# A first raw-engine version of the two-layer graph network, with decay weights built as bf16 exponent bits and hand-written semaphores on all five engines

A Trainium2 kernel in raw Bass, reviewed for correctness before it was run.

## The reference

~~~python
import numpy as np
import jax
import jax.numpy as jnp
def _softmax(x, axis=-1):
    return jax.nn.softmax(x, axis=axis)
def _gelu(x):
    return jax.nn.gelu(x, approximate=True)
def _silu(x):
    return jax.nn.silu(x)
def _sigmoid(x):
    return jax.nn.sigmoid(x)
def _layernorm(x, axis=-1, eps=1e-05):
    m = jnp.mean(x, axis=axis, keepdims=True)
    v = jnp.var(x, axis=axis, keepdims=True)
    return (x - m) / jnp.sqrt(v + eps)
def _scatter_add(tgt, idx, src, axis=0):
    return tgt.at[idx].add(src)
def _segment_sum(src, seg, n):
    return jax.ops.segment_sum(src, seg, n)
kernel_name = 'mk_adj_resnorm_d2_adj_r2_de5e19'
def setup_inputs(seed: int=0):
    np.random.seed(seed)
    _w = jnp.asarray
    def _rec_inputs():
        import jax
        import jax.numpy as jnp
        _gk = jax.random.key(seed)
        x = -9.806e-05 + 1 * jax.random.normal(jax.random.fold_in(_gk, 1), (2048, 64), jnp.float32)
        _a = jax.random.bernoulli(jax.random.fold_in(_gk, 2), 0.000976562, (2048, 2048))
        _af = _a.astype(jnp.float32)
        adj = _af
        return (x, adj)
    x, adj = _rec_inputs()
    def _L0_gnn_setup():
        import jax, jax.numpy as jnp
        import numpy as np
        N, D_IN, D_OUT = (4096, 64, 64)
        MAX_NEIGH = 100
        DECAY = 0.5
        key = jax.random.key(seed)
        k1, k2, k3, k4 = jax.random.split(key, 4)
        stdv = 1.0 / np.sqrt(D_OUT)
        inputs = {'input': jax.random.normal(k1, (N, D_IN), dtype=jnp.float32), 'adj': jax.random.randint(k2, (N, N), 0, 2).astype(jnp.float32), 'weight': jax.random.uniform(k3, (D_IN, D_OUT), minval=-stdv, maxval=stdv, dtype=jnp.float32), 'bias': jax.random.uniform(k4, (D_OUT,), minval=-stdv, maxval=stdv, dtype=jnp.float32)}
        return inputs
    _L0_gnn_all = _L0_gnn_setup()
    _L0_gnn_in = {k: v for k, v in _L0_gnn_all.items() if k in ('weight', 'bias')}
    del _L0_gnn_all
    def _L1_gnn_setup():
        import jax, jax.numpy as jnp
        import numpy as np
        N, D_IN, D_OUT = (8192, 64, 64)
        AVG_DEG = 32.0
        L2_EPS = 1e-12
        key = jax.random.key(seed)
        kx, ka, kw, kb = jax.random.split(key, 4)
        X = jax.random.normal(kx, (N, D_IN), dtype=jnp.float32)
        adj = (jax.random.uniform(ka, (N, N)) < AVG_DEG / N).astype(jnp.float32)
        bound = 1.0 / np.sqrt(2 * D_IN)
        W = jax.random.uniform(kw, (2 * D_IN, D_OUT), dtype=jnp.float32, minval=-bound, maxval=bound)
        b = jax.random.uniform(kb, (D_OUT,), dtype=jnp.float32, minval=-bound, maxval=bound)
        return {'X': X, 'adj': adj, 'W': W, 'b': b}
    _L1_gnn_all = _L1_gnn_setup()
    _L1_gnn_in = {k: v for k, v in _L1_gnn_all.items() if k in ('W', 'b')}
    del _L1_gnn_all
    return {'x': x, 'adj': adj, 'L0_gnn_weight': _L0_gnn_in['weight'], 'L0_gnn_bias': _L0_gnn_in['bias'], 'L1_gnn_W': _L1_gnn_in['W'], 'L1_gnn_b': _L1_gnn_in['b']}
def reference(x, adj, L0_gnn_weight, L0_gnn_bias, L1_gnn_W, L1_gnn_b):
    import jax
    import jax.numpy as jnp
    def _L0_gnn_ref(input, adj, weight, bias):
        import jax, jax.numpy as jnp
        import numpy as np
        N, D_IN, D_OUT = (4096, 64, 64)
        MAX_NEIGH = 100
        DECAY = 0.5
        support = input @ weight
        mask = (adj != 0).astype(support.dtype)
        rank = jnp.cumsum(mask, axis=1)
        deg = rank[:, -1:]
        k = jnp.minimum(deg, float(MAX_NEIGH))
        pos = rank - (deg - k)
        w = mask * jnp.where(pos > 0, DECAY ** (k - pos), 0.0)
        out = w @ support + bias
        return out
    def _L1_gnn_ref(X, adj, W, b):
        import jax, jax.numpy as jnp
        import numpy as np
        N, D_IN, D_OUT = (8192, 64, 64)
        AVG_DEG = 32.0
        L2_EPS = 1e-12
        deg = jnp.clip(jnp.sum(adj, axis=1, keepdims=True) + 1.0, 1.0, None)
        h_neigh = (adj @ X + X) / deg
        concat = jnp.concatenate([X, h_neigh], axis=1)
        z = concat @ W + b
        out = jax.nn.relu(z)
        norm = jnp.linalg.norm(out, axis=1, keepdims=True)
        return out / jnp.maximum(norm, L2_EPS)
    x = _layernorm(x + _L0_gnn_ref(x, adj, L0_gnn_weight, L0_gnn_bias), axis=-1)
    x = _layernorm(x + _L1_gnn_ref(x, adj, L1_gnn_W, L1_gnn_b), axis=-1)
    return x
_drawn_inputs = setup_inputs
def setup_inputs(seed=0):
    import zlib
    import numpy as np
    out = dict(_drawn_inputs(seed))
    spreads = {}
    factors = {'L1_gnn_b': 3.942}
    for name, (base, spread) in spreads.items():
        noise = np.random.default_rng([zlib.crc32(name.encode()), seed]).standard_normal(out[name].shape)
        drawn = base * np.exp(spread * noise) if base else spread * noise
        out[name] = jnp.asarray(drawn.astype(out[name].dtype))
    for name, factor in factors.items():
        out[name] = (out[name] * factor).astype(out[name].dtype)
    return out
~~~

## The kernel

A first version; none has passed the check yet.

The kernel reads the adjacency once, transposes it on the PE into a resident bf16 `adjT`, and uses that copy for both layers. Layer 0 accumulates suffix edge counts as multiples of 128 in PSUM, so that a Relu written as int16 yields the bf16 power-of-two weights directly; the 2^27 offset is folded into the support matrix. Support and the y half of the layer-1 products are split into three bf16 parts to keep fp32 accuracy. A degree column rides along in the second aggregation, and layer-0 finishing work is placed between the adjacency copies of the second pair of row chunks.

~~~python
from contextlib import ExitStack
import concourse.bass as bass
from concourse import mybir
P = 128
N, D = 2048, 64
NB = N // P
PARTS = 3
PD = PARTS * D
CH = 512
RT = CH // P
PAIRS = N // (2 * CH)
QB = 4
UNITS = 2 * NB // QB
RING = 8
TS = 256
NEIGH = 100
EXP1 = 128
LN_EPS = 1e-5
SS_MIN = 1e-24
SUP_SCALE = 2.0 ** (127 - NEIGH)
ALU = mybir.AluOpType
ACT = mybir.ActivationFunctionType
AX_X = mybir.AxisListType.X
F32 = mybir.dt.float32
BF16 = mybir.dt.bfloat16
I16 = mybir.dt.int16
def build(nc, x, adj, w0, b0, w1, b1, out):
    with ExitStack() as ctx:
        def sb(name, shape, dt):
            return ctx.enter_context(nc.sbuf_tensor(name, shape, dt))
        def psum(name, shape, dt):
            return ctx.enter_context(nc.psum_tensor(name, shape, dt))
        def sem(name):
            return ctx.enter_context(nc.semaphore(name))
        stage = sb("stage", [P, RING, RT, QB * P], F32)
        adjT = sb("adjT", [P, NB, N], BF16)
        wts = sb("wts", [P, 2, 2, CH], BF16)
        xs = sb("xs", [P, NB, D], F32)
        xb = sb("xb", [P, NB, D], F32)
        xT = sb("xT", [P, NB // 2, P], F32)
        sup32 = sb("sup32", [P, NB, D], F32)
        sup = sb("sup", [P, NB, PD], BF16)
        x1 = sb("x1", [P, NB, D], F32)
        x1T = sb("x1T", [P, NB // 2, P], F32)
        yu = sb("yu", [P, NB, 2, D], F32)
        ysp = sb("ysp", [P, NB, PD + 2], BF16)
        suffix = sb("suffix", [P, P], BF16)
        rest = sb("rest", [P, P], BF16)
        ident16 = sb("ident16", [P, P], BF16)
        ident32 = sb("ident32", [P, P], F32)
        wd0 = sb("wd0", [P, 2, D], F32)
        wd1 = sb("wd1", [P, 2, 2, D], F32)
        b0row = sb("b0row", [P, D], F32)
        b1row = sb("b1row", [P, D], F32)
        t0 = sb("t0", [P, RT, D], F32)
        t1 = sb("t1", [P, RT, D], F32)
        t2 = sb("t2", [P, RT, D], F32)
        col = sb("col", [P, 8, RT], F32)
        outs = sb("outs", [P, NB, D], F32)
        acc = psum("acc", [P, 2 * RT, TS], F32)
        tmp = psum("tmp", [P, 2, CH], F32)
        cnt = psum("cnt", [P, 2, CH], F32)
        x_loaded = sem("x_loaded")
        par_loaded = sem("par_loaded")
        adj_loaded = [sem(f"adj_loaded{i}") for i in range(RING)]
        zeroed = sem("zeroed")
        consts = sem("consts")
        tmp_full = sem("tmp_full")
        tmp_read = sem("tmp_read")
        cnt_done = [sem(f"cnt_done{i}") for i in range(2)]
        w_ready = [sem(f"w_ready{i}") for i in range(2)]
        w_used = [sem(f"w_used{i}") for i in range(2)]
        sup_ready = sem("sup_ready")
        acc_read = sem("acc_read")
        x1_ready = sem("x1_ready")
        y_ready = sem("y_ready")
        agg_done = sem("agg_done")
        agg_read = sem("agg_read")
        chain = sem("chain")
        to_act = sem("to_act")
        from_act = sem("from_act")
        out_ready = sem("out_ready")
        stored = sem("stored")
        X_FILLS = 4
        groups = [(p, 7 - k, c) for p in range(PAIRS) for k in range(NB // 2) for c in range(2)]
        fills = [("x", h) for h in range(2)] + [("sup", h) for h in range(2)]
        Y0_AT = 6
        for i, g in enumerate(groups):
            if i == 2 * (NB // 2) + Y0_AT:
                fills += [("x1T", 0), ("x1T", 1), ("yu", 0), ("yu", 1)]
            fills.append(("adj", g))
        fills += [("x1T", 2), ("x1T", 3), ("yu", 2), ("yu", 3)]
        number = {f: i for i, f in enumerate(fills)}
        def unit(p, bp, c):
            return p * UNITS + (NB // QB - 1 - bp // 2) * 2 + c
        def nth(p, b):
            return p * NB + NB - 1 - b
        x_v = x.rearrange("(t p) d -> p t d", p=P)
        out_v = out.rearrange("(t p) d -> p t d", p=P)
        adj_v = adj.rearrange("(c r p) (q n) -> c q p r n", r=RT, p=P, n=QB * P)
        block = ctx.enter_context(nc.Block())
        @block.sync
        def _(sp):
            sp.dma_start(xs[:, :, :], x_v).then_inc(x_loaded, 16)
            for p in range(PAIRS):
                for q in range(NB // QB):
                    for c in range(2):
                        u = p * UNITS + 2 * q + c
                        if u >= RING:
                            v = u - RING
                            old = (v // UNITS, 2 * (NB // QB - 1 - v % UNITS // 2), v % 2)
                            sp.wait_ge(tmp_full, number[("adj", old)] + 1)
                        sp.dma_start(stage[:, u % RING, :, :],
                                     adj_v[2 * p + c, NB // QB - 1 - q]).then_inc(adj_loaded[u % RING], 16)
            for g in range(NB // RT):
                sp.wait_ge(out_ready, g + 1)
                sp.dma_start(out_v[:, g * RT:(g + 1) * RT, :],
                             outs[:, g * RT:(g + 1) * RT, :]).then_inc(stored, 16)
            sp.wait_ge(stored, 16 * (NB // RT))
        @block.gpsimd
        def _(pool):
            nc.gpsimd.memset(suffix[:], -float(EXP1)).then_inc(zeroed, 1)
            nc.gpsimd.memset(rest[:], -float(EXP1)).then_inc(zeroed, 1)
            nc.gpsimd.memset(ident16[:], 0.0).then_inc(zeroed, 1)
            nc.gpsimd.memset(ident32[:], 0.0).then_inc(zeroed, 1)
            nc.gpsimd.memset(wd0[:], 0.0).then_inc(zeroed, 1)
            nc.gpsimd.memset(wd1[:], 0.0).then_inc(zeroed, 1)
            nc.gpsimd.memset(ysp[:, :, PD:PD + 2], 1.0).then_inc(zeroed, 1)
            pool.wait_ge(zeroed, 7)
            def select(t, op, fill, s=1):
                return nc.gpsimd.affine_select(out=t[:, :], in_=t[:, :], compare_op=op, fill=fill, base=0,
                                               pattern=[[-s, P]], channel_multiplier=s)
            select(ident32, ALU.not_equal, 1.0).then_inc(consts, 1)
            select(ident16, ALU.not_equal, 1.0).then_inc(consts, 1)
            select(suffix, ALU.is_ge, 0.0).then_inc(consts, 1)
            select(rest, ALU.is_ge, 0.0, -1).then_inc(consts, 1)
            pool.wait_ge(consts, 4)
            select(suffix, ALU.not_equal, float(EXP1 * NEIGH)).then_inc(consts, 1)
            select(rest, ALU.not_equal, -float(EXP1 * (NEIGH + 1))).then_inc(consts, 1)
        @block.scalar
        def _(act):
            act.wait_ge(zeroed, 7)
            for h in range(2):
                act.dma_start(wd0[h * D:(h + 1) * D, h, :], w0).then_inc(par_loaded, 16)
                act.dma_start(wd1[h * D:(h + 1) * D, h, 0, :], w1[D:2 * D, :]).then_inc(par_loaded, 16)
                act.dma_start(wd1[h * D:(h + 1) * D, h, 1, :], w1[0:D, :]).then_inc(par_loaded, 16)
            act.dma_start(b0row[:, :], b0.partition_broadcast(P)).then_inc(par_loaded, 16)
            act.dma_start(b1row[:, :], b1.partition_broadcast(P)).then_inc(par_loaded, 16)
            def root(n):
                act.wait_ge(to_act, n + 1)
                nc.scalar.activation(col[:, 1, :], col[:, 0, :], ACT.Sqrt).then_inc(from_act, 1)
            for p in range(PAIRS):
                for b in reversed(range(NB)):
                    for c in range(2):
                        n = nth(p, b)
                        act.wait_ge(cnt_done[c], n + 1)
                        if n >= 2:
                            act.wait_ge(w_used[c], n - 1)
                        nc.scalar.activation(wts[:, c, b % 2, :].bitcast(I16), cnt[:, c, :],
                                             ACT.Relu).then_inc(w_ready[c], 1)
                    if p == 1 and b in (15, 14):
                        root(15 - b)
            root(2)
            root(3)
            for g in range(NB // RT):
                root(4 + 2 * g)
                root(5 + 2 * g)
        @block.vector
        def _(dve):
            steps = [0]
            def link(ins):
                steps[0] += 1
                ins.then_inc(chain, 1)
                dve.wait_ge(chain, steps[0])
            roots = [0]
            def tmp_bank(f):
                n = number[f]
                dve.wait_ge(tmp_full, n + 1)
                return tmp[:, n % 2, :]
            def split(src, dst, work):
                link(nc.vector.tensor_copy(dst[:, :, 0:D], src))
                link(nc.vector.tensor_tensor(work, src, dst[:, :, 0:D], ALU.subtract))
                link(nc.vector.tensor_copy(dst[:, :, D:2 * D], work))
                return nc.vector.tensor_tensor(dst[:, :, 2 * D:3 * D], work, dst[:, :, D:2 * D], ALU.subtract)
            def spread(v):
                return v.unsqueeze(2).to_broadcast([P, RT, D])
            def newton_root():
                to = roots[0]
                roots[0] += 1
                dve.wait_ge(from_act, to + 1)
                link(nc.vector.reciprocal(col[:, 2, :], col[:, 1, :]))
                link(nc.vector.tensor_tensor(col[:, 2, :], col[:, 2, :], col[:, 0, :], ALU.mult))
                link(nc.vector.tensor_tensor(col[:, 2, :], col[:, 2, :], col[:, 1, :], ALU.add))
                link(nc.vector.tensor_scalar(col[:, 2, :], col[:, 2, :], 0.5, None, ALU.mult))
                link(nc.vector.reciprocal(col[:, 3, :], col[:, 2, :]))
            def layernorm(src, dst):
                link(nc.vector.reduce_sum(col[:, 4, :], src[:, :, :], AX_X))
                link(nc.vector.scalar_tensor_tensor(out=t2[:, :, :], in0=spread(col[:, 4, :]), scalar=-1.0 / D,
                                                    in1=src[:, :, :], op0=ALU.mult, op1=ALU.add))
                link(nc.vector.tensor_tensor(t1[:, :, :], t2[:, :, :], t2[:, :, :], ALU.mult))
                link(nc.vector.reduce_sum(col[:, 5, :], t1[:, :, :], AX_X))
                nc.vector.tensor_scalar(col[:, 0, :], col[:, 5, :], 1.0 / D, LN_EPS,
                                        ALU.mult, ALU.add).then_inc(to_act, 1)
                newton_root()
                return nc.vector.tensor_tensor(dst, t2[:, :, :], spread(col[:, 3, :]), ALU.mult)
            def finish_layer0(ch):
                c, t = ch % 2, ch * RT
                sums = acc[:, c * RT:(c + 1) * RT, 0:PD].rearrange("p t (k d) -> p t d k", k=PARTS)
                dve.wait_ge(w_used[c], (ch // 2 + 1) * NB)
                nc.vector.reduce_sum(t0[:, :, :], sums, AX_X).then_inc(acc_read, 1)
                dve.wait_ge(acc_read, ch + 1)
                link(nc.vector.tensor_tensor(t0[:, :, :], t0[:, :, :], xb[:, t:t + RT, :], ALU.add))
                layernorm(t0, x1[:, t:t + RT, :]).then_inc(x1_ready, 1)
            def x1_transposed(ch):
                bank = tmp_bank(("x1T", ch))
                nc.vector.tensor_copy(x1T[:, 2 * ch:2 * ch + 2, :],
                                      bank[:, 0:2 * P].rearrange("p (k n) -> p k n", k=2)).then_inc(tmp_read, 1)
            def layer1_products(ch):
                bank = tmp_bank(("yu", ch))
                t = ch * RT
                yv = yu[:, t:t + RT, :, :]
                nc.vector.tensor_copy(yv, bank.rearrange("p (t s d) -> p t s d", t=RT, s=2)).then_inc(tmp_read, 1)
                dve.wait_ge(tmp_read, number[("yu", ch)] + 1)
                split(yu[:, t:t + RT, 0, :], ysp[:, t:t + RT, :], t0[:, :, :]).then_inc(y_ready, 1)
                link(nc.vector.tensor_tensor(yu[:, t:t + RT, 1, :], yu[:, t:t + RT, 1, :],
                                             b1row[:, :].unsqueeze(1).to_broadcast([P, RT, D]), ALU.add))
            for h in range(2):
                bank = tmp_bank(("x", h))
                nc.vector.tensor_copy(xT[:, 4 * h:4 * h + 4, :],
                                      bank.rearrange("p (k n) -> p k n", k=4)).then_inc(tmp_read, 1)
            for h in range(2):
                bank = tmp_bank(("sup", h))
                nc.vector.tensor_scalar(sup32[:, 8 * h:8 * h + 8, :], bank.rearrange("p (t d) -> p t d", d=D),
                                        SUP_SCALE, None, ALU.mult).then_inc(tmp_read, 1)
            dve.wait_ge(tmp_read, X_FILLS)
            split(sup32[:, :, :], sup[:, :, :], xb[:, :, :]).then_inc(sup_ready, 1)
            dve.wait_ge(sup_ready, 1)
            dve.wait_ge(par_loaded, 16 * 8)
            dve.wait_ge(x_loaded, 16)
            link(nc.vector.tensor_tensor(xb[:, :, :], xs[:, :, :],
                                         b0row[:, :].unsqueeze(1).to_broadcast([P, NB, D]), ALU.add))
            for i, g in enumerate(groups):
                p, bp, c = g
                if i == 2 * (NB // 2) + 2:
                    finish_layer0(0)
                    finish_layer0(1)
                if i == 2 * (NB // 2) + Y0_AT:
                    x1_transposed(0)
                    x1_transposed(1)
                    layer1_products(0)
                    layer1_products(1)
                bank = tmp_bank(("adj", g))
                i0 = (2 * p + c) * CH
                nc.vector.tensor_copy(adjT[:, 2 * bp:2 * bp + 2, i0:i0 + CH],
                                      bank.bitcast(BF16).rearrange("p (k n) -> p k n", k=2)).then_inc(tmp_read, 1)
            finish_layer0(2)
            finish_layer0(3)
            x1_transposed(2)
            x1_transposed(3)
            layer1_products(2)
            layer1_products(3)
            for g in range(NB // RT):
                t = g * RT
                bank = acc[:, (g % 2) * RT:(g % 2 + 1) * RT, :]
                dve.wait_ge(agg_done, g + 1)
                nc.vector.tensor_scalar(col[:, 6, :], bank[:, :, PD], 1.0, 1.0, ALU.add, ALU.max).then_inc(agg_read, 1)
                nc.vector.reduce_sum(t0[:, :, :], bank[:, :, 0:PD].rearrange("p t (k d) -> p t d k", k=PARTS),
                                     AX_X).then_inc(agg_read, 1)
                dve.wait_ge(agg_read, 2 * (g + 1))
                link(nc.vector.reciprocal(col[:, 7, :], col[:, 6, :]))
                link(nc.vector.tensor_tensor(t0[:, :, :], t0[:, :, :], yu[:, t:t + RT, 0, :], ALU.add))
                link(nc.vector.tensor_tensor(t0[:, :, :], t0[:, :, :], spread(col[:, 7, :]), ALU.mult))
                link(nc.vector.tensor_tensor(t0[:, :, :], t0[:, :, :], yu[:, t:t + RT, 1, :], ALU.add))
                link(nc.vector.tensor_scalar(t0[:, :, :], t0[:, :, :], 0.0, None, ALU.max))
                link(nc.vector.tensor_tensor(t1[:, :, :], t0[:, :, :], t0[:, :, :], ALU.mult))
                link(nc.vector.reduce_sum(col[:, 5, :], t1[:, :, :], AX_X))
                nc.vector.tensor_scalar(col[:, 0, :], col[:, 5, :], SS_MIN, None, ALU.max).then_inc(to_act, 1)
                newton_root()
                link(nc.vector.tensor_tensor(t0[:, :, :], t0[:, :, :], spread(col[:, 3, :]), ALU.mult))
                link(nc.vector.tensor_tensor(t0[:, :, :], t0[:, :, :], x1[:, t:t + RT, :], ALU.add))
                layernorm(t0, outs[:, t:t + RT, :]).then_inc(out_ready, 1)
        @block.tensor
        def _(pe):
            def tmp_bank(f):
                n = number[f]
                if n >= 2:
                    pe.wait_ge(tmp_read, n - 1)
                return tmp[:, n % 2, :]
            def transpose_adj(i):
                p, bp, c = groups[i]
                u = unit(p, bp, c)
                pe.wait_ge(adj_loaded[u % RING], 16 * (u // RING + 1))
                bank = tmp_bank(("adj", groups[i])).bitcast(BF16)
                halves = stage[:, u % RING, :, :].bitcast(BF16)
                for k in range(2):
                    for r in range(RT):
                        j0 = ((2 * bp + k) % QB) * P
                        last = nc.tensor.transpose(bank[:, k * CH + r * P:k * CH + (r + 1) * P],
                                                   halves[:, r, 2 * j0 + 1:2 * (j0 + P):2], ident16[:, :])
                last.then_inc(tmp_full, 1)
            def count(p, b, c):
                n = nth(p, b)
                i0 = (2 * p + c) * CH
                if n >= 1:
                    pe.wait_ge(w_ready[c], n)
                pe.wait_ge(tmp_read, number[("adj", (p, b // 2, c))] + 1)
                if b < NB - 1:
                    nc.tensor.matmul(cnt[:, c, :], rest[:, :], adjT[:, b + 1, i0:i0 + CH], start=False, stop=False,
                                     skip_group_check=True)
                nc.tensor.matmul(cnt[:, c, :], suffix[:, :], adjT[:, b, i0:i0 + CH], start=(b == NB - 1), stop=True,
                                 skip_group_check=True).then_inc(cnt_done[c], 1)
            def weigh(p, b, c):
                n = nth(p, b)
                pe.wait_ge(w_ready[c], n + 1)
                if n == 0:
                    pe.wait_ge(sup_ready, 1)
                if b == NB - 1 and p > 0:
                    pe.wait_ge(acc_read, 2 * (p - 1) + c + 1)
                for r in range(RT):
                    last = nc.tensor.matmul(acc[:, c * RT + r, 0:PD], wts[:, c, b % 2, r * P:(r + 1) * P],
                                            sup[:, b, :], start=(b == NB - 1 and r % 2 == 0), stop=(b == 0),
                                            skip_group_check=True)
                last.then_inc(w_used[c], 1)
            def transpose_x1(ch):
                pe.wait_ge(x1_ready, ch + 1)
                bank = tmp_bank(("x1T", ch))
                for k in range(2):
                    last = nc.tensor.transpose(bank[:, k * P:(k + 1) * P],
                                               x1[:, ch * RT + 2 * k:ch * RT + 2 * k + 2, :].rearrange("p t d -> p (t d)"),
                                               ident32[:, :])
                last.then_inc(tmp_full, 1)
            def multiply_x1(ch):
                pe.wait_ge(tmp_read, number[("x1T", ch)] + 1)
                bank = tmp_bank(("yu", ch))
                for k in range(2):
                    last = nc.tensor.matmul(bank[:, k * TS:(k + 1) * TS], x1T[:, 2 * ch + k, :],
                                            wd1[:, :, :, :].rearrange("p t s d -> p (t s d)"), start=True, stop=True)
                last.then_inc(tmp_full, 1)
            pe.wait_ge(consts, 6)
            pe.wait_ge(x_loaded, 16)
            for h in range(2):
                bank = tmp[:, h, :]
                for k in range(4):
                    t = 8 * h + 2 * k
                    last = nc.tensor.transpose(bank[:, k * P:(k + 1) * P],
                                               xs[:, t:t + 2, :].rearrange("p t d -> p (t d)"), ident32[:, :])
                last.then_inc(tmp_full, 1)
            pe.wait_ge(par_loaded, 16 * 8)
            for h in range(2):
                bank = tmp_bank(("sup", h))
                for k in range(4):
                    last = nc.tensor.matmul(bank[:, k * P:(k + 1) * P], xT[:, 4 * h + k, :],
                                            wd0[:, :, :].rearrange("p t d -> p (t d)"), start=True, stop=True)
                last.then_inc(tmp_full, 1)
            transpose_adj(0)
            transpose_adj(1)
            i = 2
            before = None
            for p in range(PAIRS):
                for b in reversed(range(NB)):
                    count(p, b, 0)
                    if before:
                        weigh(*before, 0)
                    if i < len(groups):
                        if i == 2 * (NB // 2) + Y0_AT:
                            transpose_x1(0)
                            transpose_x1(1)
                            multiply_x1(0)
                            multiply_x1(1)
                        transpose_adj(i)
                        i += 1
                    count(p, b, 1)
                    if before:
                        weigh(*before, 1)
                    before = (p, b)
            weigh(*before, 0)
            weigh(*before, 1)
            for ch in (2, 3):
                transpose_x1(ch)
            for ch in (2, 3):
                multiply_x1(ch)
            pe.wait_ge(y_ready, 4)
            for g in range(NB // RT):
                if g >= 2:
                    pe.wait_ge(agg_read, 2 * (g - 1))
                for r in range(RT):
                    for b in range(NB):
                        t = g * RT + r
                        last = nc.tensor.matmul(acc[:, (g % 2) * RT + r, 0:PD + 1], adjT[:, b, t * P:(t + 1) * P],
                                                ysp[:, b, 0:PD + 1], start=(b == 0 and r % 2 == 0),
                                                stop=(b == NB - 1), skip_group_check=True)
                last.then_inc(agg_done, 1)
_INS = ['x', 'adj', 'L0_gnn_weight', 'L0_gnn_bias', 'L1_gnn_W', 'L1_gnn_b']
_OUTS = [((N, D), 'float32')]
def kernel(**inputs):
    import numpy as _np
    import concourse.bacc as _bacc
    from concourse import mybir as _mybir
    from concourse.bass_utils import run_bass_kernel_spmd as _run
    nc = _bacc.Bacc("TRN2", target_bir_lowering=False, num_devices=1)
    arrays, args = {}, []
    for name in _INS:
        a = _np.ascontiguousarray(inputs[name])
        arrays[f"in_{name}_dram"] = a
        args.append(nc.dram_tensor(f"in_{name}_dram", a.shape, _mybir.dt.from_np(a.dtype), kind="ExternalInput").ap())
    for i, (shape, dtype) in enumerate(_OUTS):
        dt = _mybir.dt.from_np(_np.dtype(dtype))
        args.append(nc.dram_tensor(f"out_{i}_dram", shape, dt, kind="ExternalOutput").ap())
    build(nc, *args)
    r = _run(nc, [arrays], core_ids=[0])
    return r.results[0]["out_0_dram"]
~~~

## The check

The check is the build for the chip, then a run in the instruction-level simulator with its race detector on. The run must end, and the outputs must be finite and agree with the reference within bounds. The ways it can end:

A. it passes
B. a data race: two accesses to the same memory (SBUF, PSUM or DRAM) that nothing orders, a PSUM bank conflict among them
C. a semaphore race: a wait that different increments can meet, or an increment or clear that is not ordered with a wait and can change what the wait sees
D. deadlock or hang: instructions wait on each other for ever, whether the build finds the cycle, the simulator stops, or the run times out
E. NaN or inf turns up in an output or on the way
F. wrong values: finite, but they differ from the reference by more than the check allows
G. a read of memory that was never written or still holds another tile's data, or an access out of bounds
H. the build refuses the kernel: no space, an operand or instruction that the hardware rules do not allow, or a check of the builder such as low-precision accumulation
I. the chip stops the program with an error

## The review, before the run

**Space.** SBUF adds up to about 190.9 KB per partition: `stage` and `adjT` take 64 KiB each and the rest about 60 KB. That fits. PSUM is exactly eight banks: `acc` four, `tmp` two, `cnt` two.

**Fill numbering of `tmp`.** The PE fills in the order x, x, sup, sup, adj 0 to 21, x1T0, x1T1, yu0, yu1, adj 22 to 31, x1T2, x1T3, yu2, yu3. DVE drains in the same order, and `number` encodes it. The PE waits `tmp_read >= n - 1`, which is the read of fill n-2 in the same bank. `xT` and `x1T` are covered by those counts as well.

**Stage ring.** Units 8 to 15 wait for `number[("adj", old)] + 1`. `old` is the even block pair, the second and last reader of that slot (unit 8 waits for group (0,6,0)). Each slot has its own semaphore, awaited at 16 and then 32.

**Interlock at group 18, the likeliest deadlock.**
- DVE stops with `tmp_read` at 22 and waits for `w_used[0] >= 16`. The PE reaches that weigh at step 16, after `count(1,15,0)`, which needs only group 16.
- `transpose_adj(18)` needs 21, `count(1,15,1)` needs 22 and `transpose_adj(19)` needs 22. All are met.
- ACT runs `root(0)` after both Relus of b=15, so `from_act` arrives. `weigh(1,15,0)` needs `acc_read` 1, which DVE has already given.
- `root(1)` needs `count(1,14,1)`, which precedes `weigh(1,15,1)` and its wait for `acc_read` 2. No cycle.
- At group 22, `transpose_x1(0)` needs `tmp_read` 25 and `transpose_adj(22)` needs 29. DVE supplies both.

**`cnt` and `wts`.** The PE waits `w_ready[c] >= n` before touching `cnt` again. ACT waits `w_used[c] >= n - 1`, the weigh of n-2, which used the same `b % 2` buffer. Parity carries across pairs because b=0 is followed by b=15.

**`acc`.** Two 256-column slots share a bank, and only even r sets `start`. The Trainium skill's PSUM page says such a start clears written-bits over the whole bank, so the odd slot overwrites first and accumulates after. This holds for pair 1 and for the final aggregation, including column 192. Reuse is guarded by `acc_read`, then by `y_ready >= 4`, then by `agg_read >= 2*(g-1)`.

**DVE self-dependences.** Read-after-write pairs go through `link` or a named wait (`acc_read`, `agg_read`, `tmp_read`, `from_act`). The last multiply of `layernorm` and the last subtract of `split` in `layer1_products` are not awaited directly. Their operands (`t2`, `col[:, 3]`, `t0`) are rewritten only after DVE has waited on a later DVE instruction. In-order completion covers that.

**Other counts.** `zeroed` is 7, `consts` 4 then 6, `par_loaded` 8×16. There are 12 roots on both sides. `stored` is awaited only at its total.

**Weights.** `suffix` has 12800 on the diagonal and -128 for k>j; `rest` has -12928 on the diagonal and -128 for k<j. Their sum is -128 everywhere, so each finished block subtracts its whole count. An edge gives 128·(100-c), which is exponent field 100-c and value 2^(-27-c). For c>=100 or no edge, Relu gives 0. All constants are exact in bf16, and 2^27 on the support cancels the offset.

**Layouts.** The odd bf16 halves of fp32 0/1 values are exact. The block-diagonal `wd0` and `wd1` give y from `w1[D:2D]` and u from `w1[0:D]`, as the concat order requires. Degree is `max(deg+1, 1)`. Clamping at 1e-24 keeps a zero row at zero, so no division yields NaN.

**Uninitialised reads.** Only `acc` columns 0 to 192 are read, all written. `ysp` ones are ordered through `consts`.

**Hardware rules.** A bf16 transpose writes bf16 with unit step and even runs on 4-byte starts. No GpSimd or DMA touches PSUM. Every engine operand starts at partition 0. ACT writes int16 to SBUF, not PSUM.

**Least trust.** `nc.scalar.activation(wts[...].bitcast(I16), ...)` and the size-changing `bitcast(BF16)` with a step-2 slice depend on what the builder accepts. Next comes the treatment of shared-bank groups under `skip_group_check`.

Chances: A 76%, B 6%, C 2%, D 3%, E 1%, F 4%, G 1%, H 6%, I 1%.

Forecast: A

## The result

The version passed the check.

## Why

The pass came from one build and one simulator run with the race detector on. No earlier try and no run with a part left out is shown, so every "would have broken" below is reasoned from the code and marked not run.

**Finishing layer 0 inside the copy loop.** DVE enters `finish_layer0(0)` at group 18, when `tmp_read` stands at 4 + 18 = 22. On the PE, `count(1,15,0)` needs 21, and `weigh(0,0,0)` comes after it in program order. That weigh supplies the sixteenth `w_used[0]` that DVE waits for. `count(1,15,1)` needs 22, and the ACT `root(0)` comes after both Relus of b=15, so `from_act` arrives too.

- With the insertion at `2 * (NB // 2)`, `tmp_read` would stop at 20. The PE would wait for 21 in `count(1,15,0)`, ahead of the weigh DVE needs: a deadlock (not run).
- With `+ 1` it would stop at 21. The weigh would go through, but `count(1,15,1)` would wait for 22 and hold back `root(0)`: also a deadlock (not run).

The value 2 is therefore the smallest that works.

**Two accumulators in one bank.** `start=(b == NB - 1 and r % 2 == 0)` clears the bank's written-bits once, before the odd slot's first matmul. The odd slot then overwrites and afterwards adds. In `weigh`, r runs inside b. A start on every r would clear the even slot's bits after its b=15 product, and its b=14 matmul would overwrite that product, giving wrong values (not run). In the last aggregation r is outside b, so the same slip would come after the even slot had finished.

**Stage reuse.** `old` names the even block pair of a unit, and pairs are visited downwards, so it is the last reader. Waiting for the odd pair would let the DMA overwrite a slot the PE still has to transpose (not run).

**`cnt` and `wts`.** Each `cnt[:, c, :]` is one bank, held by `pe.wait_ge(w_ready[c], n)` until ACT has read count n-1. `wts` has two buffers per c, and `act.wait_ge(w_used[c], n - 1)` waits for the weigh of n-2, the earlier user of that buffer. Asking for one less in the first wait would let the PE write a bank ACT is reading (not run).

**Exponent arithmetic.** Diagonal 12800 and later edges at -128 give 128·(100-c), whose bf16 bits mean 2^(-27-c). `SUP_SCALE` is 2^27. `rest` then brings the finished block to -128 per edge. 12800 and 12928 are 100 and 101 times 128, exact in bf16. With no edge, the sum is zero or less and Relu gives 0.

**Square roots.** `newton_root` averages s and v/s after the ACT `Sqrt`, then takes a reciprocal. `LN_EPS` and `SS_MIN` keep its argument above zero.

The evidence does not settle how close the outputs came to the bounds, whether the three-part bf16 split or the Newton step was needed, or whether rows with 100 or more later edges work. At an edge probability of about 0.001 over 2048 columns, rows hold about two edges, so that cutoff is not reached.

## On a chip

The `Sqrt` table's error was measured on trn2 at up to 58 ULP over [1,2) by the Trainium skill's ScalarE page; the Newton step in the code should shrink it. The rounding of fp32 matmuls on the PE and the ACT write of fp32 counts as int16 rest on nothing shown for a chip. The shared-bank use of `start` agrees with the zero-region behaviour measured on trn2 that the review cites.

## The review in hindsight

The forecast was right. The deciding step was the interlock trace, "DVE stops with `tmp_read` at 22 and waits for `w_used[0] >= 16`". It put numbers on three engines and showed that the PE, ACT and DVE each have what they need. The `acc` paragraph was the second support, since it tied the even-r `start` to bank-wide clearing of bits.

Two places are thinner than the rest. The review never mentions the arithmetic of `newton_root`, which every normalisation passes through; it counts the roots, places `root(0)` and `root(1)` in the interlock and notes the 1e-24 clamp. It also says "In-order completion covers that" about the unlinked last multiply and subtract without a source. The race detector raised nothing there, but the review names the operands without listing each pair of instructions.

Its least-trusted place, the `bitcast` operands (int16 on the ACT output, size-changing BF16 elsewhere), turned out to be accepted by the build. Nothing printed earlier shows the builder's rule, so the doubt was fair.

## What to carry to other kernels

When work that waits on a later pipeline stage is inserted into a copy loop, write down the semaphore values at the insertion point and check that every engine it waits for can reach its increment with just those values and the increments that the inserted work has already given. When two accumulators share a PSUM bank and its quadrants, check the loop order along with the `start` flags: a second start clears the first group's bits too, so look for matmuls that the first group still has to add. When a ring slot has several readers on one in-order engine, check that the refill wait names the last one in visiting order; readers on other engines must be covered too, by waits of their own or by what the awaited engine had already waited for.
